# Attention by head group: units reordered, stack loads split per group, sums copied early

A Trainium2 kernel in raw Bass, reviewed for correctness before it was run.

## The reference

~~~python
import numpy as np
import jax
import jax.numpy as jnp
def _softmax(x, axis=-1):
    return jax.nn.softmax(x, axis=axis)
def _gelu(x):
    return jax.nn.gelu(x, approximate=True)
def _silu(x):
    return jax.nn.silu(x)
def _sigmoid(x):
    return jax.nn.sigmoid(x)
def _layernorm(x, axis=-1, eps=1e-05):
    m = jnp.mean(x, axis=axis, keepdims=True)
    v = jnp.var(x, axis=axis, keepdims=True)
    return (x - m) / jnp.sqrt(v + eps)
def _scatter_add(tgt, idx, src, axis=0):
    return tgt.at[idx].add(src)
def _segment_sum(src, seg, n):
    return jax.ops.segment_sum(src, seg, n)
kernel_name = 'mk_audio_tower_d1_tok_audfeat768_r4_405c2b'
def setup_inputs(seed: int=0):
    np.random.seed(seed)
    _w = jnp.asarray
    def _rec_inputs():
        import jax
        import jax.numpy as jnp
        _rk = jax.random.key(seed)
        x = -0.000222058 + 0.999998 * jax.random.normal(jax.random.fold_in(_rk, 1), (4, 1024, 192), jnp.float32)
        return x
    x = _rec_inputs()
    def _L0_tok_setup():
        import jax, jax.numpy as jnp
        import numpy as np
        B, S, D, K = (8, 1024, 192, 7)
        EPS = 1e-05
        key = jax.random.key(seed)
        k0, k1, k2, k3, k4 = jax.random.split(key, 5)
        return {'x': jax.random.normal(k0, (B, S, D), jnp.float32), 'w_dw': jax.random.normal(k1, (D, 1, K), jnp.float32) * 0.2, 'b_dw': jax.random.normal(k2, (D,), jnp.float32) * 0.02, 'w_pw': jax.random.normal(k3, (D, D, 1), jnp.float32) * 0.03, 'b_pw': jax.random.normal(k4, (D,), jnp.float32) * 0.02, 'gamma': jnp.ones((D,), jnp.float32), 'beta': jnp.zeros((D,), jnp.float32)}
    _L0_tok_all = _L0_tok_setup()
    _L0_tok_in = {k: v for k, v in _L0_tok_all.items() if k in ('w_dw', 'b_dw', 'w_pw', 'b_pw', 'gamma', 'beta')}
    del _L0_tok_all
    def _L0_attn_setup():
        import math
        import jax, jax.numpy as jnp
        import numpy as np
        D_MODEL = 192
        NUM_HEADS = 12
        NUM_KV_HEADS = 12
        FEATURE_DIM = 16
        HEAD_DIM = D_MODEL // NUM_KV_HEADS
        EPS = 1e-12
        R2 = math.sqrt(2.0)
        RD = math.sqrt(FEATURE_DIM)
        RRD = math.sqrt(RD)
        def taylor_exp(x):
            b, h, l, f = x.shape
            x2 = (x[..., :, None] * x[..., None, :]).reshape(b, h, l, f * f) / R2
            ones = jnp.ones((b, h, l, 1), dtype=x.dtype)
            return jnp.concatenate([ones, x / RRD, x2 / RD], axis=-1)
        key = jax.random.key(seed)
        k0, k1, k2, k3, k4 = jax.random.split(key, 5)
        B, L = (1, 128)
        hidden_states = jax.random.normal(k0, (B, L, D_MODEL), dtype=jnp.float32)
        s = 0.02
        Wq = jax.random.normal(k1, (FEATURE_DIM * NUM_HEADS, D_MODEL), dtype=jnp.float32) * s
        Wk = jax.random.normal(k2, (FEATURE_DIM * NUM_KV_HEADS, D_MODEL), dtype=jnp.float32) * s
        Wv = jax.random.normal(k3, (NUM_KV_HEADS * HEAD_DIM, D_MODEL), dtype=jnp.float32) * s
        Wo = jax.random.normal(k4, (D_MODEL, NUM_HEADS * HEAD_DIM), dtype=jnp.float32) * s
        return {'hidden_states': hidden_states, 'Wq': Wq, 'Wk': Wk, 'Wv': Wv, 'Wo': Wo}
    _L0_attn_all = _L0_attn_setup()
    _L0_attn_in = {k: v for k, v in _L0_attn_all.items() if k in ('Wq', 'Wk', 'Wv', 'Wo')}
    del _L0_attn_all
    def _L0_ffn_setup():
        import jax, jax.numpy as jnp
        import numpy as np
        B, N, D, E = (2, 512, 192, 8)
        H = 4 * D
        TARGET_SPARSITY = 0.6
        K_KEEP = int(N * (1.0 - TARGET_SPARSITY))
        V_MAX, FEAT_CLAMP, ETA = (3.0, 10.0, 1.0)
        def _bk_gii(v):
            dr, di = (v, jnp.full_like(v, -ETA))
            def cf(reverse):
                init = (jnp.full((v.shape[0],), 1e+18, v.dtype), jnp.zeros((v.shape[0],), v.dtype))
                def step(c, d):
                    ar, ai = c
                    drr, dii = d
                    den = ar * ar + ai * ai
                    out = (drr - ar / den, dii + ai / den)
                    return (out, out)
                _, (r, i) = jax.lax.scan(step, init, (dr.T, di.T), reverse=reverse)
                return (r.T, i.T)
            ar, ai = cf(False)
            br, bi = cf(True)
            cr, ci = (ar + br - dr, ai + bi - di)
            den = cr * cr + ci * ci
            return (cr / den, -ci / den)
        key = jax.random.key(seed)
        ks = jax.random.split(key, 8)
        s = 0.02
        return {'x': jax.random.normal(ks[0], (B, N, D), jnp.float32), 'Wg': jax.random.normal(ks[1], (D, E), jnp.float32) * s, 'bg': jnp.zeros((E,), jnp.float32), 'W1': jax.random.normal(ks[2], (E, D, H), jnp.float32) * s, 'b1': jnp.zeros((E, H), jnp.float32), 'W2': jax.random.normal(ks[3], (E, H, D), jnp.float32) * s, 'b2': jnp.zeros((E, D), jnp.float32), 'Wv': jax.random.normal(ks[4], (D,), jnp.float32) * s, 'bv': jnp.zeros((), jnp.float32), 'Wm': jax.random.normal(ks[5], (D,), jnp.float32) * s, 'bm': jnp.zeros((), jnp.float32), 'Wo': jax.random.normal(ks[6], (2, D), jnp.float32) * s, 'bo': jnp.zeros((D,), jnp.float32), 'bk_scale': jnp.ones((), jnp.float32)}
    _L0_ffn_all = _L0_ffn_setup()
    _L0_ffn_in = {k: v for k, v in _L0_ffn_all.items() if k in ('Wg', 'bg', 'W1', 'b1', 'W2', 'b2', 'Wv', 'bv', 'Wm', 'bm', 'Wo', 'bo', 'bk_scale')}
    del _L0_ffn_all
    return {'x': x, 'L0_tok_w_dw': _L0_tok_in['w_dw'], 'L0_tok_b_dw': _L0_tok_in['b_dw'], 'L0_tok_w_pw': _L0_tok_in['w_pw'], 'L0_tok_b_pw': _L0_tok_in['b_pw'], 'L0_tok_gamma': _L0_tok_in['gamma'], 'L0_tok_beta': _L0_tok_in['beta'], 'L0_attn_Wq': _L0_attn_in['Wq'], 'L0_attn_Wk': _L0_attn_in['Wk'], 'L0_attn_Wv': _L0_attn_in['Wv'], 'L0_attn_Wo': _L0_attn_in['Wo'], 'L0_ffn_Wg': _L0_ffn_in['Wg'], 'L0_ffn_bg': _L0_ffn_in['bg'], 'L0_ffn_W1': _L0_ffn_in['W1'], 'L0_ffn_b1': _L0_ffn_in['b1'], 'L0_ffn_W2': _L0_ffn_in['W2'], 'L0_ffn_b2': _L0_ffn_in['b2'], 'L0_ffn_Wv': _L0_ffn_in['Wv'], 'L0_ffn_bv': _L0_ffn_in['bv'], 'L0_ffn_Wm': _L0_ffn_in['Wm'], 'L0_ffn_bm': _L0_ffn_in['bm'], 'L0_ffn_Wo': _L0_ffn_in['Wo'], 'L0_ffn_bo': _L0_ffn_in['bo'], 'L0_ffn_bk_scale': _L0_ffn_in['bk_scale']}
def reference(x, L0_tok_w_dw, L0_tok_b_dw, L0_tok_w_pw, L0_tok_b_pw, L0_tok_gamma, L0_tok_beta, L0_attn_Wq, L0_attn_Wk, L0_attn_Wv, L0_attn_Wo, L0_ffn_Wg, L0_ffn_bg, L0_ffn_W1, L0_ffn_b1, L0_ffn_W2, L0_ffn_b2, L0_ffn_Wv, L0_ffn_bv, L0_ffn_Wm, L0_ffn_bm, L0_ffn_Wo, L0_ffn_bo, L0_ffn_bk_scale):
    import jax
    import jax.numpy as jnp
    def _L0_tok_ref(x, w_dw, b_dw, w_pw, b_pw, gamma, beta):
        import jax, jax.numpy as jnp
        import numpy as np
        B, S, D, K = (8, 1024, 192, 7)
        EPS = 1e-05
        d = w_dw.shape[0]
        h = jnp.transpose(x, (0, 2, 1))
        h = jax.lax.conv_general_dilated(h, w_dw, window_strides=(1,), padding='SAME', dimension_numbers=('NCH', 'OIH', 'NCH'), feature_group_count=d) + b_dw[None, :, None]
        h = jnp.einsum('od,bds->bos', w_pw[:, :, 0], h) + b_pw[None, :, None]
        h = jax.nn.relu(h)
        h = jax.lax.reduce_window(h, -jnp.inf, jax.lax.max, (1, 1, 2), (1, 1, 2), 'VALID')
        h = jnp.transpose(h, (0, 2, 1))
        y = jnp.real(jnp.fft.fft2(h))
        mu = jnp.mean(y, axis=-1, keepdims=True)
        var = jnp.var(y, axis=-1, keepdims=True)
        return (y - mu) * jax.lax.rsqrt(var + EPS) * gamma + beta
    def _L0_attn_ref(hidden_states, Wq, Wk, Wv, Wo):
        import math
        import jax, jax.numpy as jnp
        import numpy as np
        D_MODEL = 192
        NUM_HEADS = 12
        NUM_KV_HEADS = 12
        FEATURE_DIM = 16
        HEAD_DIM = D_MODEL // NUM_KV_HEADS
        EPS = 1e-12
        R2 = math.sqrt(2.0)
        RD = math.sqrt(FEATURE_DIM)
        RRD = math.sqrt(RD)
        def taylor_exp(x):
            b, h, l, f = x.shape
            x2 = (x[..., :, None] * x[..., None, :]).reshape(b, h, l, f * f) / R2
            ones = jnp.ones((b, h, l, 1), dtype=x.dtype)
            return jnp.concatenate([ones, x / RRD, x2 / RD], axis=-1)
        b, l, _ = hidden_states.shape
        q = (hidden_states @ Wq.T).reshape(b, l, NUM_HEADS, FEATURE_DIM).transpose(0, 2, 1, 3)
        k = (hidden_states @ Wk.T).reshape(b, l, NUM_KV_HEADS, FEATURE_DIM).transpose(0, 2, 1, 3)
        v = (hidden_states @ Wv.T).reshape(b, l, NUM_KV_HEADS, HEAD_DIM).transpose(0, 2, 1, 3)
        q = taylor_exp(q)
        k = taylor_exp(k)
        kv = k[..., None, :] * v[..., :, None]
        kv = jnp.cumsum(kv, axis=2)
        num = jnp.einsum('bhlD,bhldD->bhld', q, kv)
        den = jnp.einsum('bhlD,bhlD->bhl', q, jnp.cumsum(k, axis=2)) + EPS
        y = num / den[..., None]
        y = y.transpose(0, 2, 1, 3).reshape(b, l, NUM_HEADS * HEAD_DIM)
        return y @ Wo.T
    def _L0_ffn_ref(x, Wg, bg, W1, b1, W2, b2, Wv, bv, Wm, bm, Wo, bo, bk_scale):
        import jax, jax.numpy as jnp
        import numpy as np
        B, N, D, E = (2, 512, 192, 8)
        H = 4 * D
        TARGET_SPARSITY = 0.6
        K_KEEP = int(N * (1.0 - TARGET_SPARSITY))
        V_MAX, FEAT_CLAMP, ETA = (3.0, 10.0, 1.0)
        def _bk_gii(v):
            dr, di = (v, jnp.full_like(v, -ETA))
            def cf(reverse):
                init = (jnp.full((v.shape[0],), 1e+18, v.dtype), jnp.zeros((v.shape[0],), v.dtype))
                def step(c, d):
                    ar, ai = c
                    drr, dii = d
                    den = ar * ar + ai * ai
                    out = (drr - ar / den, dii + ai / den)
                    return (out, out)
                _, (r, i) = jax.lax.scan(step, init, (dr.T, di.T), reverse=reverse)
                return (r.T, i.T)
            ar, ai = cf(False)
            br, bi = cf(True)
            cr, ci = (ar + br - dr, ai + bi - di)
            den = cr * cr + ci * ci
            return (cr / den, -ci / den)
        probs = jax.nn.softmax(x @ Wg + bg, axis=-1)
        top_p = jnp.max(probs, axis=-1)
        comb = jax.nn.one_hot(jnp.argmax(probs, -1), E, dtype=x.dtype) * top_p[..., None]
        h = jax.nn.gelu(jnp.einsum('bnd,edh->ebnh', x, W1) + b1[:, None, None, :])
        y = jnp.einsum('ebnh,ehd->ebnd', h, W2) + b2[:, None, None, :]
        ffn_out = jnp.einsum('ebnd,bne->bnd', y, comb)
        v = jnp.clip(ffn_out @ Wv + bv, -V_MAX, V_MAX)
        scores = jax.nn.sigmoid(x @ Wm + bm)
        thr = jax.lax.top_k(scores, K_KEEP)[0][:, -1]
        mask = (scores >= thr[:, None]).astype(x.dtype)
        gr, gi = _bk_gii(v)
        feats = jnp.clip(jnp.stack([gr, gi], -1) * mask[..., None], -FEAT_CLAMP, FEAT_CLAMP)
        return ffn_out + bk_scale * (feats @ Wo + bo)
    h = _L0_tok_ref(x, L0_tok_w_dw, L0_tok_b_dw, L0_tok_w_pw, L0_tok_b_pw, L0_tok_gamma, L0_tok_beta)
    h = h + _L0_attn_ref(_layernorm(h, axis=-1), L0_attn_Wq, L0_attn_Wk, L0_attn_Wv, L0_attn_Wo)
    h = h + _L0_ffn_ref(_layernorm(h, axis=-1), L0_ffn_Wg, L0_ffn_bg, L0_ffn_W1, L0_ffn_b1, L0_ffn_W2, L0_ffn_b2, L0_ffn_Wv, L0_ffn_bv, L0_ffn_Wm, L0_ffn_bm, L0_ffn_Wo, L0_ffn_bo, L0_ffn_bk_scale)
    return h
_drawn_inputs = setup_inputs
def setup_inputs(seed=0):
    import zlib
    import numpy as np
    out = dict(_drawn_inputs(seed))
    spreads = {'L0_tok_gamma': (1.0, 0.2),
     'L0_tok_beta': (0.0, 0.1),
     'L0_ffn_bg': (0.0, 0.601),
     'L0_ffn_b1': (0.0, 0.8),
     'L0_ffn_b2': (0.0, 0.445),
     'L0_ffn_bo': (0.0, 0.1)}
    factors = {'L0_attn_Wq': 8.0,
     'L0_attn_Wk': 8.0,
     'L0_attn_Wv': 5.44,
     'L0_attn_Wo': 5.75,
     'L0_ffn_W1': 3.888,
     'L0_ffn_W2': 3.597,
     'L0_ffn_Wv': 28.667,
     'L0_ffn_Wm': 8.0,
     'L0_ffn_Wo': 8.0}
    for name, (base, spread) in spreads.items():
        noise = np.random.default_rng([zlib.crc32(name.encode()), seed]).standard_normal(out[name].shape)
        drawn = base * np.exp(spread * noise) if base else spread * noise
        out[name] = jnp.asarray(drawn.astype(out[name].dtype))
    for name, factor in factors.items():
        out[name] = (out[name] * factor).astype(out[name].dtype)
    return out
~~~

## The kernel before

This version passed the check below.

Parts that the change does not touch are left out, as marked.

~~~python
from contextlib import ExitStack
import concourse.bass as bass
from concourse import mybir
P = 128
F32 = mybir.dt.float32
I32 = mybir.dt.int32
BF16 = mybir.dt.bfloat16
ALU = mybir.AluOpType
ACT = mybir.ActivationFunctionType
AX = mybir.AxisListType.X
B, S, D = 4, 1024, 192
DC = D // 2
TAPS = 7
HALO = TAPS // 2
N = S // 2
NT = N // P
TT = B * NT
NC = D // 2 + 1
NS = D // 2 - 1
HEADS, HD = 12, 16
QUAD = 32
HG = HEADS // 4
PARTS = 3
Q_PART = (0, 0, 0, 1, 1, 1, 2, 2)
K_PART = (0, 1, 2, 0, 1, 2, 0, 1)
STACK_LOADS = len(Q_PART) + 3
PAIRS = HEADS // 2
UNITS = ([(j, tuple(range(2 * i, 2 * i + 2))) for j in range(2) for i in range(PAIRS)]
         + [(j, tuple(range(4 * g, 4 * g + 4))) for j in range(2, NT) for g in range(HG)])
NU = len(UNITS)
FIRST_QUAD = 2 * PAIRS
E, HID = 8, 768
HC = HID // P
SLOT_TILES = TT + E - 1
KEEP = int(N * (1.0 - 0.6))
LCH = 32
CH = N // LCH
GR = 4
SL = LCH // GR
LEVELS = CH.bit_length() - 1
GROUP_SCALE = 2.0 ** -7
ROW = D + 2
EPS_LN = 1e-5
EPS_ATTN = 2e-12
V_MAX, CLAMP = 3.0, 10.0
MAGIC = float(0x5F3759DF)
RSQRT_ROUNDS = 3
class Steps:
    def __init__(self, eng, sem):
        self.eng, self.sem, self.count = eng, sem, 0
    def mark(self, ins):
        ins.then_inc(self.sem, 1)
        self.count += 1
        return ins
    def settle(self, but=0):
        self.eng.wait_ge(self.sem, self.count - but)
    def then(self, ins):
        self.mark(ins)
        self.settle()
def ahead(eng, sem, value):
    if not (isinstance(value, int) and value <= 0):
        eng.wait_ge(sem, value)
def build(nc, t):
    with ExitStack() as ctx:
        def sb(name, shape, dt=F32):
            return ctx.enter_context(nc.sbuf_tensor(name, shape, dt))
        def sem(name):
            return ctx.enter_context(nc.semaphore(name))
        ring = [ctx.enter_context(nc.psum_tensor(f"ring{i}", [P, 2, 512], F32)) for i in range(2)]
        att = [ctx.enter_context(nc.psum_tensor(f"att{i}", [P, 512], F32)) for i in range(HG)]
        misc = ctx.enter_context(nc.psum_tensor("misc", [P, 512], F32))
        def squares(u):
            j, heads = UNITS[u]
            return (prob if len(heads) == 2 else prob4)[:, u % 4, :, 0:N - P * j]
        ring4 = [r[:, :, :].rearrange("p a (b n) -> p (a b) n", b=2) for r in ring]
        wdw = sb("wdw", [DC, 2, TAPS])
        vec2 = sb("vec2", [DC, 2, 2])
        wpw = sb("wpw", [DC, 2, D])
        dft_c = sb("dft_c", [DC, 2, D])
# ... lines 80 to 83 left out
        wv = sb("wv", [DC, 2, D])
        wo = sb("wo", [P, HG, D])
        ident = sb("ident", [P, P])
        tri_strict = sb("tri_strict", [P, P])
# ... lines 88 to 104 left out
        w1b = w1b_area[0:DC + 1, :]
        stacks = w1b_area[:].bitcast(BF16).rearrange("p (s h n) -> p s h n", s=2, h=HEADS)
        q_stack, k_stack = stacks[:, 0, :, :], stacks[:, 1, :, :]
        idle = sb("idle", [P, 2 * P], BF16)
        wvrow = sb("wvrow", [P, D])
# ... lines 110 to 122 left out
        k_area = sb("k_area", [DC + 1, 2 * HID])
        assert PARTS * N <= 2 * HID
        q_parts, k_parts = ([area[0:DC, i * N:i * N + N].bitcast(BF16).rearrange("p (c n) -> p c n", c=2)
                             for i in range(PARTS)] for area in (q_area, k_area))
        rest = x2T[0:DC, :, :]
        va = sb("va", [P, NT, HEADS, QUAD])
        probs = sb("probs", [P, 4 * 2 * N])
        prob = probs[:].rearrange("p (a h n) -> p a h n", a=4, h=2)
        prob4 = probs[:].rearrange("p (a h n) -> p a h n", a=4, h=4)
        rden_wide = probs[:, 0:HG * NT * P].rearrange("p (g h c) -> p g h c", h=4, c=QUAD)
        pbias = sb("pbias", [P, HG * NT])
        oT = sb("oT", [P, HG, N])
        rden = sb("rden", [P, HG * NT, 4])
        h_all = sb("h_all", [P, TT, D])
        x2_all = sb("x2_all", [P, TT, ROW])
# ... lines 138 to 197 left out
        def dram(name, shape, dt=F32):
            return nc.dram_tensor(name, shape, dt, kind="Internal").ap()
        part_dram = [dram(f"{n}_parts", (PARTS, HD, HEADS, N), BF16) for n in "qk"]
        xs_dram = dram("tokens_by_expert", (SLOT_TILES * P, ROW))
        ffn_dram = dram("ffn_by_token", (B * N + SLOT_TILES * P, D + 1))
# ... lines 203 to 224 left out
        q_rest, k_rest = sem("q_rest"), sem("k_rest")
        s_part_out = [sem("q_parts_stored"), sem("k_parts_stored")]
        s_stack = sem("stacks_loaded")
        xt_done = sem("xn_transposed")
        xt_copied = sem("xnT_copied")
# ... lines 230 to 232 left out
        pre_copied = sem("prefix_copied")
        s_done = sem("scores_done")
        sq_done = sem("squared")
        p_ready = sem("weights_ready")
        av_done = sem("weights_used")
        ot_copied = sem("attention_sums_copied")
        den_done = sem("denominators_by_token")
# ... lines 240 to 277 left out
        CONV = [(wdw, "w_dw"), (vec2, "vec2"), (ident, "ident")]
        FRONT = [(wpw, "w_pw"), (dft_c, "dft_c"), (cos_n, "cos_n"), (sin_n, "sin_n")]
        ATTN = [(gamma, "gamma"), (beta, "beta"), (wq, "wq"), (wk, "wk"), (wv, "wv"),
                (pick, "pick"), (steps, "steps"), (ones, "ones"), (epscol, "epscol")]
        MOE = [(tri_strict, "tri_strict"), (rev, "rev"), (thr, "thr"), (tidx, "tidx"), (wgm, "wgm"),
               (wvrow, "wvrow"), (bvcol, "bvcol"), (wof, "wof"), (scale3, "scale3"), (token_row, "token_row")]
        TILE_PAIRS = (SLOT_TILES - 1) // 2
        LAST_PAIR = TILE_PAIRS - 1
        assert SLOT_TILES % 2 == 1
        FIRST_SCATTERS = TT // 2 + TT // 4
        WARM_PROJECT, WARM_EXPERTS, WARM_FEATURES = 100, 32, 18
        def order(front, project, attend):
            front(0)
            project(0)
            front(1)
            attend(0)
            project(1)
            for b in range(1, B):
                if b + 1 < B:
                    front(b + 1)
                attend(b)
                if b + 1 < B:
                    project(b + 1)
        @block.sync
        def _(sp):
            def load(dst, name, s):
                sp.dma_start(dst if isinstance(dst, bass.AP) else dst[:], t[name]).then_inc(s, 16)
            def load_x(b):
                if b > 0:
                    sp.wait_ge(tap_sums_done, 1)
                    sp.wait_ge(conv_done, 2 * b)
                sp.dma_start(xin[:, :, HALO:HALO + S], t["x"][b]).then_inc(s_x, 16)
            for dst, name in CONV:
                load(dst, name, s_wc)
            load_x(0)
            for dst, name in FRONT:
                load(dst, name, s_wf)
            load_x(1)
            for dst, name in ATTN:
                load(dst, name, s_wa)
            sp.wait_ge(zeroed, 2)
            for q in range(4):
                sp.dma_start(wo[QUAD * q:QUAD * q + HD, :, :], t["wo"][q]).then_inc(s_wo, 16)
            def front(b):
                if 0 < b < B - 1:
                    load_x(b + 1)
            def project(b):
                def store_parts(dram_, parts, ready, out):
                    for i in range(PARTS):
                        sp.wait_ge(ready[i], b + 1)
                        if b > 0 and i == 0:
                            sp.wait_ge(s_stack, 16 * STACK_LOADS * b)
                        for o in range(2):
                            sp.dma_start(dram_[i, :, 6 * o:6 * o + 6, :].rearrange("d h n -> d (h n)"),
                                         parts[i][:, o, :]).then_inc(out, 16)
                store_parts(part_dram[0], q_parts, (q1_ready, q2_ready, q3_ready), s_part_out[0])
                store_parts(part_dram[1], k_parts, (k1_ready, k2_ready, k3_ready), s_part_out[1])
                sp.wait_ge(s_part_out[0], 16 * 2 * PARTS * (b + 1))
                if b > 0:
                    sp.wait_ge(s_done, NU * b)
                for r, i in enumerate(Q_PART):
                    sp.dma_start(q_stack[HD * r:HD * r + HD, :, :].rearrange("p h n -> p (h n)"),
                                 part_dram[0][i].rearrange("d h n -> d (h n)")).then_inc(s_stack, 16)
                sp.wait_ge(s_part_out[1], 16 * 2 * PARTS * (b + 1))
                for first in range(0, len(K_PART), PARTS):
                    m = min(PARTS, len(K_PART) - first)
                    sp.dma_start(k_stack[HD * first:HD * (first + m), :, :].rearrange("p h n -> p (h n)"),
                                 part_dram[1][0:m].rearrange("i d h n -> (i d) (h n)")).then_inc(s_stack, 16)
            def attend(b):
                pass
            sp.dma_start(xs_dram, t["empty_rows"]).then_inc(s_fill, 16)
            for dst, name in MOE:
                load(dst, name, s_wm)
            sp.dma_start(w1a[:], t["w1a"]).then_inc(s_w1a, 16)
            order(front, project, attend)
            sp.wait_ge(row_done, B)
            sp.wait_ge(conv_done, 2 * B)
            sp.dma_start(w2[:], t["w2"]).then_inc(s_w2, 16)
            sp.wait_ge(s_done, NU * B)
            for rows in (slice(0, DC), slice(DC, DC + 1)):
                sp.dma_start(w1b[rows, :], t["w1b"][rows, :]).then_inc(s_w1b, 16)
            sp.wait_ge(wo_done, B)
            sp.dma_start(b2, t["b2"].to_broadcast([P, E * D])).then_inc(s_w2, 16)
            sp.wait_ge(xt_done, B)
            load(scan_tab, "scan_tab", s_scan)
            sp.wait_ge(st_copied, 1)
            sp.dma_start(sc_dram.rearrange("(t n) -> t n", n=P), score_t[:]).then_inc(s_sc_out, 16)
            sp.wait_ge(s_sc_out, 16)
            sp.wait_ge(conv_done, 2 * B)
            sp.wait_ge(pw_done, 2 * B)
            sp.dma_start(wide[:], sc_dram[None, :].to_broadcast([P, B * N])).then_inc(s_sc_in, 16)
            sp.wait_ge(s_scatter[0], 16 * FIRST_SCATTERS)
            sp.wait_ge(s_scatter[1], 16 * (TT - FIRST_SCATTERS))
            def load_slots(i, slot):
                sp.dma_start(xs[slot], xs_dram[bass.ds(i * P, P), :]).then_inc(s_xs[slot], 16)
            def load_pair(i):
                for value, slot in ((2 * i, 1), (2 * i + 1, 0)):
                    ahead(sp, xst_done, value)
                    load_slots(value + 1, slot)
            load_slots(0, 0)
            sp.dma_start(meta[:], xs_dram[:, D:ROW].rearrange("(t p) k -> p t k", p=P)).then_inc(s_meta, 16)
            load_pair(0)
            with sp.Fori(1, TILE_PAIRS) as i:
                load_pair(i)
            sp.wait_ge(mt_copied, 1)
            sp.dma_start(mask_l[:], mask_t[:]).then_inc(s_mask, 16)
            sp.wait_ge(s_ys[0], 16 * (TILE_PAIRS + 1))
            sp.wait_ge(s_ys[1], 16 * TILE_PAIRS)
            sp.dma_start(v_raw[0:B * CH, :], v_lanes, allow_slow_non_contiguous=True).then_inc(s_lane, 16)
            sp.wait_ge(t2_done, B)
            for b in range(B):
                sp.dma_start(x2_all[:, NT * b:NT * b + NT, 0:D],
                             ffn_dram[N * b:N * b + N, 0:D].rearrange("(n p) d -> p n d", p=P)
                             ).then_inc(s_ffn[b], 16)
            sp.wait_ge(feat_ready, 1)
            sp.wait_ge(f3_ones, 1)
# ... lines 394 to 401 left out
        def _(pool):
# ... lines 403 to 408 left out
            pool.wait_ge(pool_step, 2)
            nc.gpsimd.memset(va[:, :, :, HD:HD + 1], 1.0).then_inc(zeroed, 1)
            def front(b):
                pass
            def project(b):
                pass
            def attend(b):
                for n in range(NU):
                    pool.wait_ge(sq_done, NU * b + n + 1)
                    diag = squares(n)[:, :, 0:P]
                    nc.gpsimd.affine_select(diag, diag, [[0, len(UNITS[n][1])], [1, P]], ALU.is_ge, minus_one,
                                            base=0, channel_multiplier=-1).then_inc(p_ready, 1)
            order(front, project, attend)
            pool.wait_ge(s_fill, 16)
            pool.wait_ge(x2_ready, B)
            pool.wait_ge(pos_ready, 1)
            for i in range(TT):
                nc.gpsimd.indirect_dma_start(xs_dram, bass.IndirectOffsetOnAxis(pos_i[:, i:i + 1], 0),
                                             x2_all[:, i, :], None).then_inc(s_scatter[i // FIRST_SCATTERS], 16)
            pool.wait_ge(mask_ready, 1)
            nc.gpsimd.memset(f3, 0.0).then_inc(pool_step, 1)
            pool.wait_ge(pool_step, 3)
            nc.gpsimd.memset(f3[0:3, :], 1.0).then_inc(f3_ones, 1)
            def store_slots(i, slot):
                pool.wait_ge(target_ready, i + 1)
                pool.wait_ge(vc_ready, i + 1)
                nc.gpsimd.indirect_dma_start(ffn_dram, bass.IndirectOffsetOnAxis(target[slot][:], 0),
                                             ys[slot], None).then_inc(s_ys[slot], 16)
            for i in range(SLOT_TILES):
                store_slots(i, i % 2)
            for b in range(B):
                pool.wait_ge(s_ffn[b], 16)
                hb = h_all[:, NT * b:NT * b + NT, :]
                nc.gpsimd.tensor_tensor(hb, hb, x2_all[:, NT * b:NT * b + NT, 0:D], ALU.add
                                        ).then_inc(h_added, 1)
        @block.scalar
        def _(act):
            def front(b):
                for half in range(2):
                    act.wait_ge(col_done, 2 * b + half + 1)
                    if b > 0:
                        act.wait_ge(row_done, b)
                    nc.scalar.activation(gh[:, 2 * half:2 * half + 2, :], ring[0][:, half, :].rearrange(
                        "p (i n) -> p i n", i=2)[:, :, 0:D], ACT.Copy).then_inc(gh_copied, 1)
                act.wait_ge(row_done, b + 1)
                if b > 0:
                    act.wait_ge(xn_ready, b)
                nc.scalar.activation(y[:, :, 0:NC], ring4[1][:, :, 0:NC], ACT.Copy).then_inc(a_copied, 1)
            def attend(b):
                for n in range(NU):
                    j, heads = UNITS[n]
                    act.wait_ge(s_done, NU * b + n + 1)
                    if n == 0 and b > 0:
                        act.wait_ge(den_spread, 3 * b)
                    if n >= 4 or b > 0:
                        act.wait_ge(av_done, NU * b + n - 3)
                    bank = (ring if len(heads) == 2 else ring4)[n % 2]
                    nc.scalar.activation(squares(n), bank[:, :, 0:N - P * j], ACT.Square,
                                         bias=ones[:, 0:1], scale=0.25).then_inc(sq_done, 1)
            def sums(b):
                for g in range(HG):
                    act.wait_ge(av_done, NU * b + NU - HG + g + 1)
                    if g == 0:
                        act.wait_ge(pre_copied, b + 1)
                        if b > 0:
                            act.wait_ge(wo_done, b)
                    for i in range(NT):
                        nc.scalar.activation(oT[:, g, P * i:P * i + P], att[g][:, P * i:P * i + P],
                                             ACT.Identity,
                                             bias=pbias[:, g * NT + i:g * NT + i + 1]).then_inc(ot_copied, 1)
            def project(b):
                act.wait_ge(xt_done, b + 1)
                if b > 0:
                    act.wait_ge(v_done, b)
                nc.scalar.activation(xnT[0:DC, :, :], ring[0][0:DC, :, :], ACT.Copy).then_inc(xt_copied, 1)
                if b > 0:
                    sums(b - 1)
                for s, part, ready1, ready2, rest_ready, r, out in (
                        (q_done, q_parts, q1_ready, q2_ready, q_rest, 1, s_part_out[0]),
                        (k_done, k_parts, k1_ready, k2_ready, k_rest, 0, s_part_out[1])):
                    act.wait_ge(s, b + 1)
                    if b > 0:
                        act.wait_ge(out, 16 * 2 * PARTS * b)
                    nc.scalar.activation(part[0][:], ring[r][0:DC, :, :], ACT.Copy).then_inc(ready1, 1)
                    if r == 0:
                        act.wait_ge(v_done, b + 1)
                        if b == 0:
                            act.wait_ge(zeroed, 3)
                        else:
                            act.wait_ge(av_done, NU * b)
                        nc.scalar.activation(va[:, :, :, 0:HD],
                                             ring4[1][:, :, 0:D].rearrange("p t (h d) -> p t h d", d=HD),
                                             ACT.Copy).then_inc(v_copied, 1)
                    act.wait_ge(rest_ready, b + 1)
                    nc.scalar.activation(part[1][:], rest, ACT.Copy).then_inc(ready2, 1)
                act.wait_ge(pre_done, b + 1)
                if b > 0:
                    act.wait_ge(ot_copied, 12 * b)
                nc.scalar.activation(pbias[:], misc[:, 0:HG * NT], ACT.Identity,
                                     bias=epscol[:, 0:1]).then_inc(pre_copied, 1)
            act.wait_ge(s_wc, 16 * len(CONV))
            act.wait_ge(tap_sums_done, 1)
            nc.scalar.activation(conv[:, 1, S // 2:], att[0][0:DC, :], ACT.Identity,
                                 bias=vec2[:, 0, 1:2]).then_inc(tap_sums_copied, 1)
            act.wait_ge(s_wa, 16 * len(ATTN))
            order(front, project, attend)
            sums(B - 1)
            act.wait_ge(t2_done, 1)
            for c in range(2):
                nc.scalar.activation(xnT[0:DC, c, :], att[c][0:DC, :], ACT.Copy).then_inc(t2_first_copied, 1)
# ... lines 519 to 552 left out
        def _(dve):
            st = Steps(dve, dve_step)
            def convolve(b, halves=(0, 1)):
                dve.wait_ge(s_x, 16 * (b + 1))
                if b == 0:
                    dve.wait_ge(s_wc, 16 * len(CONV))
                if b > 0:
                    dve.wait_ge(pw_done, 2 * b)
                for half in halves:
                    at = S // 2 * half
                    chunks = 1 if b == 0 and half == 1 else 2
                    for tap in range(TAPS):
                        for c in range(chunks):
# ... lines 566 to 568 left out
                            if tap == 0:
                                ins = nc.vector.tensor_scalar(dst, src, w, vec2[:, 0, c:c + 1],
                                                              ALU.mult, ALU.add)
                            else:
                                st.settle(but=chunks - 1)
                                ins = nc.vector.scalar_tensor_tensor(dst, src, w, dst, ALU.mult, ALU.add)
# ... lines 575 to 595 left out
            def pool(b):
                for half in range(2):
                    dve.wait_ge(pw_done, 2 * b + half + 1)
                    if b > 0:
                        dve.wait_ge(col_done, 2 * b)
                    part = slice(N // 2 * half, N // 2 * half + N // 2)
                    for o in range(2):
                        pairs = ring[o][0:DC, half, :].rearrange("p (n two) -> p n two", two=2)
# ... lines 604 to 614 left out
            def normalise(b):
                layernorm(lambda i: y[:, i, :], lambda i: y[:, i, :])
                if b == 0:
                    dve.wait_ge(s_wa, 16 * len(ATTN))
                else:
                    dve.wait_ge(xt_done, b)
                hb = h_all[:, NT * b:NT * b + NT, :]
# ... lines 622 to 655 left out
            def finish(b):
                dve.wait_ge(den_done, b + 1)
                st.then(nc.vector.reciprocal(rden[:], misc[:, 64:64 + HG * NT * 4].rearrange("p (g h) -> p g h", h=4)))
                nc.vector.tensor_copy(rden_wide, rden[:, :, :, None].to_broadcast([P, HG * NT, 4, QUAD])
                                      ).then_inc(rden_ready, 1)
                for g in range(HG):
                    dve.wait_ge(den_spread, 3 * b + g + 1)
                    nc.vector.tensor_tensor(oT[:, g, :], oT[:, g, :], ring[g // 2][:, g % 2, :], ALU.mult
# ... lines 664 to 673 left out
            for m in (xnT, x2T, xsT[0], xsT[1]):
                nc.vector.memset(m[DC:DC + 1, :, :], 1.0).then_inc(ones_rows, 1)
            dve.wait_ge(s_wc, 16 * len(CONV))
            nc.vector.tensor_tensor(taps, ident[0:DC, None, 0:DC].to_broadcast([DC, TAPS, DC]),
                                    wdw[:, 1, :, None].to_broadcast([DC, TAPS, DC]), ALU.mult
# ... lines 679 to 684 left out
            V = nc.vector
            dve.wait_ge(s_wm, 16 * len(MOE))
            dve.wait_ge(lg_done, B)
            st.then(V.tensor_copy(lg[:], misc[:, 0:16 * TT].rearrange("p (t e) -> p t e", e=16)[:, :, 0:E + 1]))
# ... lines 689 to 725 left out
            st.then(V.tensor_reduce(te[:], tiles, AX, ALU.add))
            V.tensor_scalar(te_i[:], te[:], float(E - 1), None, ALU.min).then_inc(te_ready, 1)
            def fetch_w1(i, slot):
                e = dve.value_load(te_i[0:1, bass.ds(i, 1)], min_val=0, max_val=E - 1)
# ... lines 730 to 736 left out
            dve.wait_ge(s_w2, 32)
            dve.wait_ge(s_part_out[0], 16 * 2 * PARTS * B)
            dve.wait_ge(s_part_out[1], 16 * 2 * PARTS * B)
            dve.wait_ge(st_done, 1)
            V.tensor_copy(score_t[:], misc[0:TT, 256:256 + P]).then_inc(st_copied, 1)
# ... lines 742 to 790 left out
            by_group = v2[:].rearrange("p (g l) -> p g l", g=GR)
            st.mark(V.tensor_scalar(vv[:, :, :, 0], by_group, V_MAX, -1.0, ALU.min, ALU.mult))
            st.then(V.tensor_scalar(vv[:, :, :, 1], by_group, V_MAX, None, ALU.min))
            for l in range(SL):
                new, one, two = qq[:, l + 2, :, :, :], qq[:, l + 1, :, :, :], qq[:, l, :, :, :]
# ... lines 796 to 872 left out
            st.then(V.tensor_tensor(gg[:], gg[:], mask_l[:, None, :].to_broadcast([half, 2, LCH]), ALU.mult))
            V.tensor_scalar(gg[:], gg[:], CLAMP, -CLAMP, ALU.min, ALU.max).then_inc(feat_ready, 1)
            for b in range(B):
                dve.wait_ge(ft_done, b + 1)
# ... lines 877 to 880 left out
        def _(pe):
# ... lines 882 to 884 left out
            def pointwise(b):
# ... lines 886 to 894 left out
                for half in range(2):
                    if b == 0 and half == 1:
                        pe.wait_ge(tap_sums_copied, 1)
                    pe.wait_ge(conv_done, 2 * b + half + 1)
# ... lines 899 to 904 left out
            def transform(b):
                for half in range(2):
                    pe.wait_ge(pool_done, 4 * b + 2 * half + 2)
                    for i in (2 * half, 2 * half + 1):
                        for c in range(2):
                            last = nc.tensor.matmul(ring4[0][:, i, 0:D], pooled[:, c, P * i:P * i + P],
                                                    dft_c[:, c, :], start=(c == 0), stop=(c == 1))
                    last.then_inc(col_done, 1)
                pe.wait_ge(gh_copied, 2 * b + 2)
                for k in range(NT):
                    for table, dst, src in ((cos_n, slice(0, NC), slice(0, NC)),
                                            (sin_n, slice(P, P + NS), slice(NC, D))):
                        for i in range(NT):
                            last = nc.tensor.matmul(ring4[1][:, k, dst], table[:, i, P * k:P * k + P],
                                                    gh[:, i, src], start=(i == 0), stop=(i == NT - 1))
                last.then_inc(row_done, 1)
            def project(b):
                pe.wait_ge(xn_ready, b + 1)
                if b > 0:
                    pe.wait_ge(sq_done, NU * b)
                for c in range(2):
                    for i in range(NT):
                        last = nc.tensor.transpose(ring[0][0:DC, c, P * i:P * i + P],
                                                   xn[:, i, DC * c:DC * c + DC], ident[:])
                last.then_inc(xt_done, 1)
                keep_clock(10, misc)
                pe.wait_ge(xt_copied, b + 1)
                for r, w, s in ((1, wq, q_done), (0, wk, k_done)):
                    for o in range(2):
                        for c in range(2):
                            last = nc.tensor.matmul(ring[r][0:DC, o, :], w[:, c, DC * o:DC * o + DC],
                                                    xnT[0:DC, c, :], start=(c == 0), stop=(c == 1))
                    last.then_inc(s, 1)
                pe.wait_ge(q_rest, b + 1)
                for i in range(NT):
                    for c in range(2):
                        last = nc.tensor.matmul(ring4[1][:, i, 0:D], xnT[0:DC, c, P * i:P * i + P],
                                                wv[:, c, :], start=(c == 0), stop=(c == 1))
                last.then_inc(v_done, 1)
                keep_clock(8, misc)
                pe.wait_ge(v_copied, b + 1)
                for g in range(HG):
                    for j in range(NT):
                        last = nc.tensor.matmul(misc[:, NT * g:NT * g + NT],
                                                va[:, j, 4 * g:4 * g + 4, :].rearrange("p h d -> p (h d)"),
                                                steps[:, j, :], start=(j == 0), stop=(j == NT - 1))
                last.then_inc(pre_done, 1)
            def attend(b):
                keep_clock(16)
                pe.wait_ge(s_stack, 16 * STACK_LOADS * (b + 1))
                pe.wait_ge(pre_copied, b + 1)
                if b < B - 1:
                    pe.wait_ge(y_done, b + 2)
                else:
                    pe.wait_ge(attn_added, B - 1)
                if b > 0:
                    pe.wait_ge(ot_copied, 12 * b)
                def scores(n):
                    j, heads = UNITS[n]
                    bank = (ring if len(heads) == 2 else ring4)[n % 2]
                    if n >= 2:
                        pe.wait_ge(sq_done, NU * b + n - 1)
                    for at, h in enumerate(heads):
                        last = nc.tensor.matmul(bank[:, at, 0:N - P * j],
                                                k_stack[:, h, P * j:P * j + P], q_stack[:, h, P * j:N],
                                                start=True, stop=True)
                    last.then_inc(s_done, 1)
                def values(n):
                    j, heads = UNITS[n]
                    pe.wait_ge(p_ready, NU * b + n + 1)
                    for at, h in enumerate(heads):
                        g, q = divmod(h, 4)
                        last = nc.tensor.matmul(att[g][QUAD * q:QUAD * q + QUAD, P * j:N],
                                                va[:, j, h, :], squares(n)[:, at, :],
                                                start=(j == 0), stop=(j == NT - 1))
                    last.then_inc(av_done, 1)
                for n in range(NU):
                    scores(n)
                    if n <= FIRST_QUAD + 1:
                        if n % 2 and n >= 3:
                            values(n - 3)
                            values(n - 2)
                    else:
                        values(n - 2)
                values(NU - 2)
                values(NU - 1)
            def turn(b):
                pe.wait_ge(x2_ready, b + 1)
                if b == 1:
                    pe.wait_ge(attn_added, B)
                if b >= 3:
                    pe.wait_ge(t2_copied, b - 2)
                for c in range(2):
                    dst = att[c][0:DC, :] if b == 0 else ring[b % 2][0:DC, c, :]
                    for i in range(NT):
                        last = nc.tensor.transpose(dst[:, P * i:P * i + P],
                                                   x2_all[:, NT * b + i, DC * c:DC * c + DC], ident[:])
                last.then_inc(t2_done, 1)
            def logits(b):
                for i in range(NT):
                    at = 16 * (NT * b + i)
                    for c in range(2):
                        last = nc.tensor.matmul(misc[:, at:at + E + 1],
                                                (xnT, x2T)[b % 2][0:DC + c, c, P * i:P * i + P],
                                                wgm[0:DC + c, c, :], start=(c == 0), stop=(c == 1))
                last.then_inc(lg_done, 1)
            def finish(b):
                for g in range(HG):
                    if g == 0:
                        pe.wait_ge(pre_copied, min(b + 2, B))
                    else:
                        keep_clock(5, att[g - 1])
                    pe.wait_ge(ot_copied, 12 * b + NT * (g + 1))
                    for i in range(NT):
                        at = 64 + 4 * (NT * g + i)
                        last = nc.tensor.matmul(misc[:, at:at + 4], oT[:, g, P * i:P * i + P], pick[:],
                                                start=True, stop=True)
                last.then_inc(den_done, 1)
                if b < B - 1:
                    keep_clock(8)
                else:
                    turn(0)
                pe.wait_ge(rden_ready, b + 1)
                if b + 1 < B:
                    pe.wait_ge(k_rest, b + 2)
                    pe.wait_ge(v_copied, b + 2)
                else:
                    pe.wait_ge(sq_done, NU * B)
                for g in range(HG):
                    for i in range(NT):
                        last = nc.tensor.transpose(ring[g // 2][:, g % 2, P * i:P * i + P],
# ... lines 1036 to 1038 left out
                if b < B - 1:
                    keep_clock(8)
                else:
                    pe.wait_ge(s_wm, 16 * len(MOE))
                    pe.wait_ge(ones_rows, 4)
                    pe.wait_ge(t2_first_copied, 2)
                    logits(0)
                pe.wait_ge(o_ready, 3 * b + 3)
                for i in range(NT):
                    for g in range(HG):
                        last = nc.tensor.matmul(ring4[0][:, i, 0:D], oT[:, g, P * i:P * i + P], wo[:, g, :],
                                                start=(g == 0), stop=(g == HG - 1))
                last.then_inc(wo_done, 1)
            pe.wait_ge(idle_zeroed, 1)
# ... lines 1053 to 1058 left out
            last.then_inc(tap_sums_done, 1)
            pe.wait_ge(s_wf, 16 * len(FRONT))
            pointwise(0)
            transform(0)
            pe.wait_ge(y_done, 1)
            keep_clock(WARM_PROJECT)
            pe.wait_ge(s_wa, 16 * len(ATTN))
            pe.wait_ge(s_wo, 16 * 4)
            project(0)
# ... lines 1068 to 1174 left out
def layouts(inp, np):
# ... lines 1176 to 1185 left out
    def by_dim(w):
        return w.T.reshape(D, 2, PAIRS, HD).transpose(0, 1, 3, 2).reshape(D, D)
    o["wq"] = chunked(by_dim(a["L0_attn_Wq"]))
    o["wk"] = chunked(by_dim(a["L0_attn_Wk"]))
    o["wv"] = chunked(a["L0_attn_Wv"].T)
    o["wo"] = np.ascontiguousarray(a["L0_attn_Wo"].T.reshape(HG, 4, HD, D).transpose(1, 2, 0, 3))
    f = np.float32
    n = np.arange(N)
# ... lines 1194 to 1201 left out
    o["tri_strict"] = (p[:, None] < p[None, :]).astype(f)
    o["pick"] = (p[:, None] == np.arange(4)[None, :] * QUAD + HD).astype(f)
    o["steps"] = np.broadcast_to((np.arange(NT)[None, :] >= np.arange(NT)[:, None]).astype(f), (P, NT, NT)).copy()
    o["ones"] = np.ones((P, P), f)
    o["epscol"] = np.where(p % QUAD == HD, f(EPS_ATTN), f(0)).astype(f)[:, None]
    o["rev"] = np.broadcast_to(np.arange(E, 0, -1).astype(f), (P, E)).copy()
    o["thr"] = np.broadcast_to((P * np.arange(TT)).astype(f), (P, TT)).copy()
# ... lines 1209 to 1235 left out
def kernel(**inputs):
# ... lines 1237 to 1241 left out
    for name, a in layouts(inputs, np).items():
        arrays[f"in_{name}"] = a
        t[name] = nc.dram_tensor(f"in_{name}", a.shape, mybir.dt.from_np(a.dtype), kind="ExternalInput").ap()
    t["out"] = nc.dram_tensor("out_0", (B * N, D), F32, kind="ExternalOutput").ap()
# ... lines 1246 to 1249 left out
~~~

## The change

The change runs each batch's attention one group of four heads at a time, instead of sweeping all heads per key block. The query and key stacks are loaded in three per-group pieces, so the tensor engine can start the first group's scores while the other groups are still arriving. A group's stack slice may be overwritten as soon as the previous batch's scores for that group are done. ScalarE copies the sums of groups 0 and 1 out of PSUM during the attention loop, which leaves only the last group's copy for the next projection.

~~~diff
--- before.py
+++ after.py
@@ -24,12 +24,13 @@
 Q_PART = (0, 0, 0, 1, 1, 1, 2, 2)
 K_PART = (0, 1, 2, 0, 1, 2, 0, 1)
 STACK_LOADS = len(Q_PART) + 3
 PAIRS = HEADS // 2
-UNITS = ([(j, tuple(range(2 * i, 2 * i + 2))) for j in range(2) for i in range(PAIRS)]
-         + [(j, tuple(range(4 * g, 4 * g + 4))) for j in range(2, NT) for g in range(HG)])
+UNITS = [u for g in range(HEADS // 4) for u in
+         [(j, tuple(range(4 * g + 2 * i, 4 * g + 2 * i + 2))) for j in range(2) for i in range(2)]
+         + [(j, tuple(range(4 * g, 4 * g + 4))) for j in range(2, NT)]]
 NU = len(UNITS)
-FIRST_QUAD = 2 * PAIRS
+GU = NU // HG
 E, HID = 8, 768
 HC = HID // P
 SLOT_TILES = TT + E - 1
 KEEP = int(N * (1.0 - 0.6))
@@ -325,25 +326,29 @@
                 def store_parts(dram_, parts, ready, out):
                     for i in range(PARTS):
                         sp.wait_ge(ready[i], b + 1)
                         if b > 0 and i == 0:
-                            sp.wait_ge(s_stack, 16 * STACK_LOADS * b)
+                            sp.wait_ge(s_stack, 16 * STACK_LOADS * HG * b)
                         for o in range(2):
                             sp.dma_start(dram_[i, :, 6 * o:6 * o + 6, :].rearrange("d h n -> d (h n)"),
                                          parts[i][:, o, :]).then_inc(out, 16)
                 store_parts(part_dram[0], q_parts, (q1_ready, q2_ready, q3_ready), s_part_out[0])
                 store_parts(part_dram[1], k_parts, (k1_ready, k2_ready, k3_ready), s_part_out[1])
                 sp.wait_ge(s_part_out[0], 16 * 2 * PARTS * (b + 1))
-                if b > 0:
-                    sp.wait_ge(s_done, NU * b)
-                for r, i in enumerate(Q_PART):
-                    sp.dma_start(q_stack[HD * r:HD * r + HD, :, :].rearrange("p h n -> p (h n)"),
-                                 part_dram[0][i].rearrange("d h n -> d (h n)")).then_inc(s_stack, 16)
-                sp.wait_ge(s_part_out[1], 16 * 2 * PARTS * (b + 1))
-                for first in range(0, len(K_PART), PARTS):
-                    m = min(PARTS, len(K_PART) - first)
-                    sp.dma_start(k_stack[HD * first:HD * (first + m), :, :].rearrange("p h n -> p (h n)"),
-                                 part_dram[1][0:m].rearrange("i d h n -> (i d) (h n)")).then_inc(s_stack, 16)
+                for g in range(HG):
+                    heads = slice(4 * g, 4 * g + 4)
+                    if b > 0:
+                        sp.wait_ge(s_done, NU * (b - 1) + GU * (g + 1))
+                    for r, i in enumerate(Q_PART):
+                        sp.dma_start(q_stack[HD * r:HD * r + HD, heads, :].rearrange("p h n -> p (h n)"),
+                                     part_dram[0][i][:, heads, :].rearrange("d h n -> d (h n)")).then_inc(s_stack, 16)
+                    if g == 0:
+                        sp.wait_ge(s_part_out[1], 16 * 2 * PARTS * (b + 1))
+                    for first in range(0, len(K_PART), PARTS):
+                        m = min(PARTS, len(K_PART) - first)
+                        sp.dma_start(k_stack[HD * first:HD * (first + m), heads, :].rearrange("p h n -> p (h n)"),
+                                     part_dram[1][0:m][:, :, heads, :].rearrange("i d h n -> (i d) (h n)")
+                                     ).then_inc(s_stack, 16)
             def attend(b):
                 pass
             sp.dma_start(xs_dram, t["empty_rows"]).then_inc(s_fill, 16)
             for dst, name in MOE:
@@ -464,11 +469,13 @@
                         act.wait_ge(av_done, NU * b + n - 3)
                     bank = (ring if len(heads) == 2 else ring4)[n % 2]
                     nc.scalar.activation(squares(n), bank[:, :, 0:N - P * j], ACT.Square,
                                          bias=ones[:, 0:1], scale=0.25).then_inc(sq_done, 1)
-            def sums(b):
-                for g in range(HG):
-                    act.wait_ge(av_done, NU * b + NU - HG + g + 1)
+                    if n > GU and n % GU == 3:
+                        sums(b, (n // GU - 1,))
+            def sums(b, groups=(HG - 1,)):
+                for g in groups:
+                    act.wait_ge(av_done, NU * b + GU * (g + 1))
                     if g == 0:
                         act.wait_ge(pre_copied, b + 1)
                         if b > 0:
                             act.wait_ge(wo_done, b)
@@ -950,9 +957,8 @@
                                                 steps[:, j, :], start=(j == 0), stop=(j == NT - 1))
                 last.then_inc(pre_done, 1)
             def attend(b):
                 keep_clock(16)
-                pe.wait_ge(s_stack, 16 * STACK_LOADS * (b + 1))
                 pe.wait_ge(pre_copied, b + 1)
                 if b < B - 1:
                     pe.wait_ge(y_done, b + 2)
                 else:
@@ -963,8 +969,10 @@
                     j, heads = UNITS[n]
                     bank = (ring if len(heads) == 2 else ring4)[n % 2]
                     if n >= 2:
                         pe.wait_ge(sq_done, NU * b + n - 1)
+                    if n % GU == 0:
+                        pe.wait_ge(s_stack, 16 * STACK_LOADS * (HG * b + n // GU + 1))
                     for at, h in enumerate(heads):
                         last = nc.tensor.matmul(bank[:, at, 0:N - P * j],
                                                 k_stack[:, h, P * j:P * j + P], q_stack[:, h, P * j:N],
                                                 start=True, stop=True)
@@ -979,13 +987,12 @@
                                                 start=(j == 0), stop=(j == NT - 1))
                     last.then_inc(av_done, 1)
                 for n in range(NU):
                     scores(n)
-                    if n <= FIRST_QUAD + 1:
-                        if n % 2 and n >= 3:
-                            values(n - 3)
-                            values(n - 2)
-                    else:
+                    if n >= 2 and n % GU in (0, 1):
+                        values(n - 2)
+                    elif n % GU in (3, 5):
+                        values(n - 3)
                         values(n - 2)
                 values(NU - 2)
                 values(NU - 1)
             def turn(b):
~~~

## The check

The check is the build for the chip, then a run in the instruction-level simulator with its race detector on. The run must end, and the outputs must be finite and agree with the reference within bounds. The ways it can end:

A. it passes
B. a data race: two accesses to the same memory (SBUF, PSUM or DRAM) that nothing orders, a PSUM bank conflict among them
C. a semaphore race: a wait that different increments can meet, or an increment or clear that is not ordered with a wait and can change what the wait sees
D. deadlock or hang: instructions wait on each other for ever, whether the build finds the cycle, the simulator stops, or the run times out
E. NaN or inf turns up in an output or on the way
F. wrong values: finite, but they differ from the reference by more than the check allows
G. a read of memory that was never written or still holds another tile's data, or an access out of bounds
H. the build refuses the kernel: no space, an operand or instruction that the hardware rules do not allow, or a check of the builder such as low-precision accumulation
I. the chip stops the program with an error

## The review, before the run

**Unit order and counts.** `UNITS` now has six units per group: two pairs at j=0, two at j=1, then quads at j=2 and j=3. NU stays 18 and GU is 6. `values` is issued as (0,1) at n=3, (2,3) at n=5, 4 at n=6 and 5 at n=7. The pattern repeats per group, and 16 and 17 come after the loop. Each unit is issued once and in order, so `av_done` counts hold.

**Accumulation in `att`.** Each head meets j=0,1,2,3 in order inside its own quadrant, with `start=(j == 0)` covering all 512 columns. This is safe.

**Score banks and probability slots.** `scores(n)` waits for the squares of n-2, and banks alternate by n%2 across pair and quad units. `squares(n)` waits for `values(n-4)`. Slot n%4 covers the same 1024 floats in both the `prob` and `prob4` views. This is safe.

**Deadlock.** `scores(8)` needs squares(6), which needs values(2), issued at n=5. `scores(11)` needs squares(9), which needs values(5), issued at n=7. The early `sums` after squares(9) needs `av_done` at 6, reached at n=7. The one after squares(15) needs 12, reached at n=13. `wo_done >= b` comes from `finish(b-1)`. That call has to precede `attend(b)` on the tensor engine, because the first square already waits on `den_spread`. No cycle is visible.

**Early sums.** ScalarE reads `att[0]` while TensorE writes `att[1]`, which are different banks. `oT` is protected by `wo_done` at g == 0, and the later groups follow on the same engine. `ot_copied` still gains 12 per batch: 4+4 in `attend`, 4 in `project` or in the final `sums(B - 1)`. `pbias` is rewritten only after `ot_copied` reaches 12*b. This is safe.

**Stack overwrite.** `sp.wait_ge(s_done, NU * (b - 1) + GU * (g + 1))` covers the readers of that head slice. Storing new parts waits for `16 * STACK_LOADS * HG * b`, the full total. The sliced APs merge contiguously (4*512 elements per row, and `(i d)` has one stride). This is safe.

**Stack arrival, the least trusted place.** Each group issues 8+3 = 11 DMAs, all incrementing the one semaphore `s_stack` by 16, or 176 per group. TensorE waits with `pe.wait_ge(s_stack, 16 * STACK_LOADS * (HG * b + n // GU + 1))`. For batch 0 that is 176, 352 and 528.

Nothing makes SP wait for group 0 to land before it issues group 1. For b=0 the `s_done` wait is skipped altogether. For b>0 the stores have already waited for batch b's projection, which follows `attend(b-1)` on TensorE, so all three `s_done` thresholds are already met. Up to 33 DMAs can therefore be in flight on one counter.

The threshold 176 can be reached by ten complete group-0 loads, part of the eleventh, and early increments of group-1 loads. The Trainium skill's DMA page says a DMA runs on up to 16 engines that finish independently. It says completion is not FIFO per issuing engine, and asks for one semaphore per in-flight slot.

The wait thus does not identify which loads have landed, and `k_stack[:, h, ...]` or `q_stack[:, h, ...]` could be read too soon. The wait for 352 has the same flaw against group 2. Only 528 is a full total. The old code waited only for the full batch total, with no later loads outstanding. Elsewhere the kernel keeps separate counters for concurrent transfers, as in `s_ffn[b]` and `s_xs[slot]`.

A semaphore per group, `s_stack[g]`, with a wait of `16 * STACK_LOADS * (b + 1)`, would close it. The race detector should object at the first group's wait, in batch 0. If the simulator completes loads in issue order, the values could still be correct, so a semaphore report is likelier than a numerical one.

**Numerics.** Arithmetic and summation order per head are unchanged.

Chances: A 14, B 7, C 72, D 2, E 0.5, F 2, G 1, H 1, I 0.5.

Forecast: C.

## The result

The version failed with a semaphore race.

~~~text
SemaphoreRace: PE (I-2934) waits for semaphore $131 stacks_loaded >= 176, which can be met by SP (I-108) (incremented it to 16), SP (I-109) (incremented it to 32), SP (I-110) (incremented it to 48), SP (I-111) (incremented it to 64), SP (I-112) (incremented it to 80), SP (I-113) (incremented it to 96), SP (I-114) (incremented it to 112), SP (I-115) (incremented it to 128), SP (I-117) (incremented it to 144), SP (I-118) (incremented it to 160), SP (I-119) (incremented it to 176) and also by SP (I-131) (incremented it to 368), SP (I-132) (incremented it to 384), SP (I-133) (incremented it to 400), SP (I-134) (incremented it to 416), SP (I-135) (incremented it to 432), SP (I-136) (incremented it to 448), SP (I-137) (incremented it to 464), SP (I-138) (incremented it to 480), SP (I-139) (incremented it to 496), SP (I-140) (incremented it to 512), SP (I-141) (incremented it to 528): on hardware the wait may pass after either.
~~~

## The repair

A later version passed the same check. Against the failing version:

~~~diff
--- before.py
+++ after.py
@@ -219,19 +219,19 @@
         gh_copied = sem("gh_copied")
         row_done = sem("token_dft_done")
         a_copied = sem("cosine_part_copied")
         y_done = sem("y_done")
         xn_ready = sem("xn_ready")
         q1_ready, q2_ready, q3_ready = sem("q_part1"), sem("q_part2"), sem("q_part3")
         k1_ready, k2_ready, k3_ready = sem("k_part1"), sem("k_part2"), sem("k_part3")
         q_rest, k_rest = sem("q_rest"), sem("k_rest")
         s_part_out = [sem("q_parts_stored"), sem("k_parts_stored")]
-        s_stack = sem("stacks_loaded")
+        s_stack = [sem(f"stacks_of_heads_loaded{g}") for g in range(HG)]
         xt_done = sem("xn_transposed")
         xt_copied = sem("xnT_copied")
         q_done, k_done, v_done = sem("q_done"), sem("k_done"), sem("v_done")
         v_copied = sem("v_copied")
         pre_done = sem("prefix_done")
         pre_copied = sem("prefix_copied")
         s_done = sem("scores_done")
         sq_done = sem("squared")
         p_ready = sem("weights_ready")
@@ -321,39 +321,39 @@
                 sp.dma_start(wo[QUAD * q:QUAD * q + HD, :, :], t["wo"][q]).then_inc(s_wo, 16)
             def front(b):
                 if 0 < b < B - 1:
                     load_x(b + 1)
             def project(b):
                 def store_parts(dram_, parts, ready, out):
                     for i in range(PARTS):
                         sp.wait_ge(ready[i], b + 1)
                         if b > 0 and i == 0:
-                            sp.wait_ge(s_stack, 16 * STACK_LOADS * HG * b)
+                            sp.wait_ge(s_stack[HG - 1], 16 * STACK_LOADS * b)
                         for o in range(2):
                             sp.dma_start(dram_[i, :, 6 * o:6 * o + 6, :].rearrange("d h n -> d (h n)"),
                                          parts[i][:, o, :]).then_inc(out, 16)
                 store_parts(part_dram[0], q_parts, (q1_ready, q2_ready, q3_ready), s_part_out[0])
                 store_parts(part_dram[1], k_parts, (k1_ready, k2_ready, k3_ready), s_part_out[1])
                 sp.wait_ge(s_part_out[0], 16 * 2 * PARTS * (b + 1))
                 for g in range(HG):
                     heads = slice(4 * g, 4 * g + 4)
                     if b > 0:
                         sp.wait_ge(s_done, NU * (b - 1) + GU * (g + 1))
                     for r, i in enumerate(Q_PART):
                         sp.dma_start(q_stack[HD * r:HD * r + HD, heads, :].rearrange("p h n -> p (h n)"),
-                                     part_dram[0][i][:, heads, :].rearrange("d h n -> d (h n)")).then_inc(s_stack, 16)
+                                     part_dram[0][i][:, heads, :].rearrange("d h n -> d (h n)")).then_inc(s_stack[g], 16)
                     if g == 0:
                         sp.wait_ge(s_part_out[1], 16 * 2 * PARTS * (b + 1))
                     for first in range(0, len(K_PART), PARTS):
                         m = min(PARTS, len(K_PART) - first)
                         sp.dma_start(k_stack[HD * first:HD * (first + m), heads, :].rearrange("p h n -> p (h n)"),
                                      part_dram[1][0:m][:, :, heads, :].rearrange("i d h n -> (i d) (h n)")
-                                     ).then_inc(s_stack, 16)
+                                     ).then_inc(s_stack[g], 16)
             def attend(b):
                 pass
             sp.dma_start(xs_dram, t["empty_rows"]).then_inc(s_fill, 16)
             for dst, name in MOE:
                 load(dst, name, s_wm)
             sp.dma_start(w1a[:], t["w1a"]).then_inc(s_w1a, 16)
             order(front, project, attend)
             sp.wait_ge(row_done, B)
             sp.wait_ge(conv_done, 2 * B)
@@ -965,19 +965,19 @@
                     pe.wait_ge(attn_added, B - 1)
                 if b > 0:
                     pe.wait_ge(ot_copied, 12 * b)
                 def scores(n):
                     j, heads = UNITS[n]
                     bank = (ring if len(heads) == 2 else ring4)[n % 2]
                     if n >= 2:
                         pe.wait_ge(sq_done, NU * b + n - 1)
                     if n % GU == 0:
-                        pe.wait_ge(s_stack, 16 * STACK_LOADS * (HG * b + n // GU + 1))
+                        pe.wait_ge(s_stack[n // GU], 16 * STACK_LOADS * (b + 1))
                     for at, h in enumerate(heads):
                         last = nc.tensor.matmul(bank[:, at, 0:N - P * j],
                                                 k_stack[:, h, P * j:P * j + P], q_stack[:, h, P * j:N],
                                                 start=True, stop=True)
                     last.then_inc(s_done, 1)
                 def values(n):
                     j, heads = UNITS[n]
                     pe.wait_ge(p_ready, NU * b + n + 1)
                     for at, h in enumerate(heads):
~~~

## Why

**The fault.** One semaphore counted three sets of loads, and a wait on a partial sum of it was read as the arrival of one particular set.

In `project(b)` SP issues the stack loads in a loop over `g`. Each group has eight query loads and three key loads, `STACK_LOADS` = 11. Each load ends in `.then_inc(s_stack, 16)`, so a group adds 176 and a batch adds 528.

On TensorE the wait at the first unit of a group is `pe.wait_ge(s_stack, 16 * STACK_LOADS * (HG * b + n // GU + 1))`. For batch 0 the thresholds are 176, 352 and 528.

Between groups SP waits only on `s_done`, and only under `if b > 0:`. In batch 0 nothing holds back the loads of groups 1 and 2 while those of group 0 are in flight. Any increments adding up to 176 meet the first wait, whichever loads they come from.

**The message, counted out.** The wait is for 176, the first threshold of batch 0. I-108 to I-115 are the eight query loads of group 0, reaching 128. I-117 to I-119 are its key loads, reaching 176. The gap at I-116 fits `sp.wait_ge(s_part_out[1], ...)`, which stands there for `g == 0` only.

The next eleven numbers, I-120 to I-130, fit group 1 and the values 192 to 352. I-131 to I-141 run from 368 to 528 and are group 2. Eleven loads of group 2 also add 176, and the checker lists them as a second way to meet the wait.

Before the change TensorE waited once per batch, for `16 * STACK_LOADS * (b + 1)`. That was the total of every load issued up to then, so no other set could stand in.

**The repair.** The decisive lines are these:

- `s_stack = [sem(f"stacks_of_heads_loaded{g}") for g in range(HG)]` makes one counter per group.
- The two `.then_inc(s_stack[g], 16)` lines send each group's loads to its own counter.
- `pe.wait_ge(s_stack[n // GU], 16 * STACK_LOADS * (b + 1))` asks for everything issued on that counter up to batch `b`.

This is a cure. The next batch's loads cannot mix in. SP issues them after `ready[i]` reaches `b + 2`, which needs the query projection in `project(b + 1)` on TensorE. Before that projection TensorE waits with `pe.wait_ge(sq_done, NU * b)`, there for all squares of batch `b`, so the scores of `attend(b)` and its three stack waits are behind it.

The store's wait became `sp.wait_ge(s_stack[HG - 1], 16 * STACK_LOADS * b)`. It follows from the list and is not the cure. It names only the last group, but the stores stay ordered after the loads of all groups: `ready[i]` at `b + 1` already implies that TensorE passed the previous batch's three stack waits.

The repair leaves the new `UNITS` order, the `values` schedule, the early `sums` and the sliced load patterns as they were. The repaired version passed with them, so they were not at fault.

**Not settled.** The message does not say why group 2 is listed and group 1 is not. By the same count the wait for 352, and the first two waits of later batches, are exposed too, but no message reports them. No output values of the failing version are shown.

## On a chip

It could do harm on a chip: TensorE could start a group's scores while part of `q_stack` or `k_stack` still holds old bytes, and the result would be wrong without an error. This rests on the Trainium skill's DMA page, which says that engines finish independently, that completion is not FIFO per issuing engine, and that stale data was observed on trn2 when two DMAs in flight shared a semaphore. This kernel itself is not shown on a chip.

## The review in hindsight

The review was right in letter and place. The deciding step was to ask what keeps later loads off the counter while a partial total is awaited: "Nothing makes SP wait for group 0 to land before it issues group 1." It worked out 176, 352 and 528, noted that only 528 is a full total, and named the first group's wait in batch 0, which is the wait in the message.

It also checked that the `s_done` wait does not help: it is skipped at b=0, and for later batches it is already met when the loads are issued. The repair it proposed, a semaphore per group with a wait of `16 * STACK_LOADS * (b + 1)`, is the one that passed.

A small difference: for the wait at 176 it spoke of early increments from group-1 loads, while the tool listed the loads of group 2. The mechanism is the same, and nothing in the forecast depended on it.

## What to carry to other kernels

When a change splits one batch of DMAs into pieces and lets the consumer start on the first piece, check whether the pieces still share a semaphore. A wait on a DMA counter does not identify the loads if increments of other loads can be counted before the awaited loads have all landed. If later loads may already be in flight, give each piece its own semaphore, wait there for that piece's full count, and check that the next round of the same piece cannot be issued before that wait has passed; the order of issue on one queue does not replace it.
